# A change to a kernel

A Trainium2 kernel in raw Bass. Each change is traced through the code before it is run; then its result is given, and at the end why.

## The inputs

From the reference program:

~~~python
kernel_name = 'mk_audio_tower_d1_tok_aud1d256_r4_f6013a'
~~~

The reference program's inputs, by name, type and shape:

~~~text
x: float32 [16, 4000]
L0_attn_Wq: float32 [64, 512]
L0_attn_Wk: float32 [64, 512]
L0_attn_Wv: float32 [64, 512]
L0_attn_Wo: float32 [512, 64]
L0_ffn_sW1: float32 [64, 64]
L0_ffn_sb1: float32 [64]
L0_ffn_sW2: float32 [64, 128]
L0_ffn_sb2: float32 [128]
L0_ffn_sW3: float32 [128, 64]
L0_ffn_sb3: float32 [64]
L0_ffn_eW1: float32 [4, 64, 128]
L0_ffn_eb1: float32 [4, 128]
L0_ffn_eW2: float32 [4, 128, 64]
L0_ffn_eb2: float32 [4, 64]
L0_ffn_eW3: float32 [4, 64, 64]
L0_ffn_eb3: float32 [4, 64]
L0_ffn_gW: float32 [64, 4]
L0_ffn_gb: float32 [4]
~~~

## The kernel

This version passes the check below. Parts that the changes do not touch are left out, as marked.

~~~python
from contextlib import ExitStack
import numpy as np
import concourse.bass as bass
from concourse import mybir
ALU = mybir.AluOpType
ACT = mybir.ActivationFunctionType
F32 = mybir.dt.float32
F16 = mybir.dt.float16
I32 = mybir.dt.int32
AX_X = mybir.AxisListType.X
NB, NS = 16, 4000
UP, WIN = 4, 64
HOP = WIN // UP
NW = (UP * (NS - 1) + 1 - WIN) // WIN + 1
P = (NW + 1) // 2
TAP = 2 * HOP + 3
TAPS = 36
NBIN = WIN // 2 + 1
F, H, E = WIN, 8, 4
R = F // 2
NG = NB // 2
TB = 2 * P
TG = 2 * TB
QSCALE = 64.0
SCORE_SCALE = float(F) ** 0.5 / QSCALE
# ... lines 26 to 31 stand in the diff
    for name, n in sizes:
# ... lines 33 to 39 stand in the diff
                   ("b1", E + 1), ("b2", 3), ("gb", E), ("b3", 2 * F)])
NV = 4 * E + 2
KV = 72
def constants():
    a = -0.75
    cf = np.zeros((128, NCF), np.float32)
    for c in range(2):
        for i in range(HOP):
            for j in range(UP):
                for k in range(4):
# ... lines 50 to 58 stand in the diff
            cf[c * WIN + n, at + NBIN + k - 1] = 0.5 * np.sin(2 * np.pi * n * k / WIN)
    for r in range(4):
        at = CF["fold4"][0] + r * R
        for k in range(R):
            cf[k, at + k] += 1
            cf[R, at + k] -= 2 if k else 1
            if k:
                cf[F - k, at + k] += 1
    for c in range(2):
        for v in range(2, 4):
            cf[c * NV + v * E:c * NV + v * E + E, CF["minus_low"][0]] = -1
        cf[c * NV + 4 * E + 1, CF["minus_low"][0]] = -1
    ch = np.zeros((128, NCH), np.float16)
    ch[:, slice(*CH["ident"])] = np.eye(128)
    for pair in range(2):
        for c in range(2):
            for v in range(2):
                for e in range(2):
                    at = CH["spread"][0] + (2 * pair + c) * 128 + e * F
                    ch[c * NV + v * E + 2 * pair + e, at:at + F] = 1
    return cf, ch
def build(nc, x, cf_in, ch_in, wa_in, wf_in, out, y_dram):
    with ExitStack() as ctx:
        def sb(name, shape, dt=F32):
            return ctx.enter_context(nc.sbuf_tensor(name, shape, dt))
        def sem(name):
            return ctx.enter_context(nc.semaphore(name))
        cf = sb("cf", [128, NCF])
        ch = sb("ch", [128, NCH], F16)
        wa = sb("wa", [F, NWA])
        wf = sb("wf", [128, NWF])
        area = sb("area", [128, 3 * NB * P + 2 * NB * F])
        tapsT = area[:, 0:NB * P]
        poly = area[:, NB * P:2 * NB * P]
        gauss = area[:, 2 * NB * P:3 * NB * P]
        spec2 = area[0:P, 3 * NB * P:].rearrange("p (t f) -> p t f", f=F)
        H1 = area[:, 0:2 * (E + 1) * TG].rearrange("p (s e n) -> p s e n", s=2, e=E + 1)
        H2 = area[:, 2 * (E + 1) * TG:2 * (E + 4) * TG].rearrange("p (s k n) -> p s k n", s=2, k=3)
        square7 = sb("square7", [128, NB * P])
        mag = sb("mag", [P, NB * 2, NBIN + 1])
        masked = sb("masked", [P, NB * 2, NBIN])
        dist = sb("dist", [P, NB * 2, NBIN])
        tok = sb("tok", [P, NB * 2, F])
        norm = sb("norm", [P, 8, NB * 2])
        xn = sb("xn", [P, NB * 2, R])
# ... lines 104 to 110 stand in the diff
        scoreW = sb("scoreW", [128, H, 2, R], F16)
        scoreP = sb("scoreP", [128, 2, 4, R], F16)
        outW = sb("outW", [128, 2, F])
        XT = sb("XT", [128, 3, TG], F16)
        YP = sb("YP", [128, 2, 2, 2, TG], F16)
        YS = sb("YS", [128, 3, H, TG], F16)
        probs = sb("probs", [P, 3, 4, TB])
        ZS = sb("ZS", [128, 2, 2, TG])
        h2 = sb("h2", [P, NB * 2, F])
# ... lines 120 to 124 left out
        X2T = sb("X2T", [128, NG, TG], F16)
# ... lines 126 to 130 left out
        gt = sb("gt", [P, 5, NB, E])
        gs = sb("gs", [P, 8, NB])
        w16 = sb("w16", [P, NB, KV], F16)
        WT = sb("WT", [KV, NB, P], F16)
        H2r = sb("H2r", [128, 2, 2, TG])
        res = sb("res", [P, 2, 2, 2, F])
        ps = ctx.enter_context(nc.psum_tensor("ps", [128, 8, 512], F32))
        def half_bank(n, rows, tiles):
            return ps[0:rows, n, :].bitcast(F16)[:, 0:tiles * 128].rearrange("p (t n) -> p t n", t=tiles)
        ident16 = ch[:, slice(*CH["ident"])]
        interp_in, const_in, const16_in, attn_w_in, ffn_w_in = (
# ... lines 142 to 149 stand in the diff
                             "wout_mm", "wout_cp"))
        xn_pool = sem("xn_pool")
        xs0_done, xs_pool, half_set, square_done, rstd_done = (
            sem(s) for s in ("xs0_done", "xs_pool", "half_set", "square_done", "rstd_done"))
        xt_mm, xt_cp, y_mm, y_hi, y_lo = (sem(s) for s in ("xt_mm", "xt_cp", "y_mm", "y_hi", "y_lo"))
        y_out = [[sem(f"y_out{i}_{k}") for k in range(2)] for i in range(2)]
        y_in = [[sem(f"y_in{i}_{k}") for k in range(2)] for i in range(3)]
        yd_mm, yd_hi, yd_lo = (sem(s) for s in ("yd_mm", "yd_hi", "yd_lo"))
        s_mm, s_act, z_mm, z_cp = (sem(s) for s in ("s_mm", "s_act", "z_mm", "z_cp"))
        ao_mm, h2_done = (sem(s) for s in ("ao_mm", "h2_done"))
        mirrored, packed = sem("mirrored"), sem("packed")
        ln_dve, ln_pool, x2s_done, x2t_mm, x2t_cp = (sem(s) for s in ("ln_dve", "ln_pool", "x2s_done", "x2t_mm", "x2t_cp"))
        w1_split, gate_mm, gate_dve, gate_act, b3_hi = (
            sem(s) for s in ("w1_split", "gate_mm", "gate_dve", "gate_act", "b3_hi"))
        route_done, wt_mm, wt_cp = (sem(s) for s in ("route_done", "wt_mm", "wt_cp"))
        l1_mm, l1_act, l1_dve, l2_mm, l2_act = (sem(s) for s in ("l1_mm", "l1_act", "l1_dve", "l2_mm", "l2_act"))
        wb_mm, mix_done, l3_mm, res_done = (
            sem(s) for s in ("wb_mm", "mix_done", "l3_mm", "res_done"))
        out_done = [sem("out_done0"), sem("out_done1")]
# ... lines 169 to 174 stand in the diff
        def stage_read(eng, g, k):
            eng.wait_ge(y_in[g % 3][k], 64 * ((g - 1) // 3 + 1))
# ... lines 177 to 187 stand in the diff
                    stage_read(sp, g - 3, k)
                sp.wait_ge(y_lo, 2 * g + k - 1)
                sp.dma_start(y_dram[g % 3][:, :, k, :], YP[:, g % 2, :, k, :]).then_inc(y_out[g % 2][k], 16)
            def read_back(g, k):
                sp.wait_ge(y_out[g % 2][k], 16 * ((g + 1) // 2))
                if g >= 3:
                    sp.wait_ge(s_mm, 8 * (g - 3) + 4 * (k + 1))
                stage = y_dram[g % 3]
                for hl in range(2):
                    for copy in range(2):
                        row = 64 * hl + R * copy
                        src = bass.AP(stage.tensor, stage.offset + (2 * hl + k) * TG,
                                      [[4 * TG, R], [R * 4 * TG, 4], [1, TG]])
                        sp.dma_start(YS[row:row + R, g % 3, 4 * k:4 * k + 4, :], src).then_inc(y_in[g % 3][k], 16)
# ... lines 202 to 206 left out
            for g in range(NG):
                sp.wait_ge(res_done, g + 1)
                sp.dma_start(out[2 * g:2 * g + 2, 0:NW - 1, :].rearrange("b (p c) f -> p b (c f)", c=2),
                             res[0:P - 1, g % 2].rearrange("p b c f -> p b (c f)")).then_inc(out_done[g % 2], 16)
                sp.dma_start(out[2 * g:2 * g + 2, NW - 1, :].rearrange("(a b) f -> a b f", a=1),
                             res[P - 1:P, g % 2, :, 0, :]).then_inc(out_done[g % 2], 16)
            for k in range(2):
                sp.wait_ge(out_done[k], 32 * (NG // 2))
        @block.tensor
        def _(pe):
            mm = nc.tensor.matmul
            def keep_warm(count):
                for _ in range(count):
# ... lines 220 to 256 stand in the diff
                       wqT[k0:k0 + F, h // 2, :], wkT[k0:k0 + F, h // 2, :].unsqueeze(1).broadcast_to([F, 2, R]),
                       start=True, stop=True)
            t.then_inc(wprod_mm, 1)
            keep_warm(6)
            pe.wait_ge(wv_cp, 1)
            for h in range(H):
                at = R * (h % 4)
                t = mm(ps[at:at + R, 2, (h // 4) * F:(h // 4 + 1) * F], wvT[:, h, :],
                       wa[:, WA["o"][0] + h * F:WA["o"][0] + (h + 1) * F], start=True, stop=True)
            t.then_inc(wout_mm, 1)
            keep_warm(6)
            def x_transpose(g):
                if g == 0:
                    pe.wait_ge(xs0_done, 1)
                    pe.wait_ge(const16_in, 16)
# ... lines 272 to 281 left out
                xt = half_bank(7 if g else 1, 128, 4)
                for i in range(4):
                    for c in range(4):
                        t = nc.tensor.transpose(xt[R * c:R * c + R, i, 0:P], xs[:, 4 * g + i, R * (c % 2):R * (c % 2) + R],
                                                ident16[0:P, 0:P])
                t.then_inc(xt_mm, 1)
            def y_project(g, k):
                pe.wait_ge(xt_cp, g + 1)
                if g == 1:
                    pe.wait_ge(packed, 2)
                else:
                    pe.wait_ge(y_lo, 2 if g == 2 else 2 * g + k - 2)
                for i in range(4):
                    last = mm(ps[R * i:R * i + R, y_bank(g, k), 0:TG], scoreP[:, k, i, :], XT[:, g % 3, :],
                              start=True, stop=True)
                last.then_inc(y_mm, 1)
            def y_pair(p):
                if p == 0:
                    pe.wait_ge(xt_cp, 1)
                    pe.wait_ge(wprod_lo, 1)
                    pe.wait_ge(wout_cp, 1)
                slot = 4 * (p % 2) + 2 * (p // 2)
                mm(ps[:, PAIR_BANK[p], 0:TG], scoreW[:, slot:slot + 2].rearrange("p h r f -> p (h r f)"), XT[:, 0, :],
                   start=True, stop=True).then_inc(yd_mm, 1)
            def scores(n):
                g, t = divmod(n, 8)
                (bb, half), cj = unit_of[t // 2], t % 2
                if g >= 1 and cj == 0 and bb == 0:
                    stage_read(pe, g, half)
                if n >= 2:
                    pe.wait_ge(s_act, n - 1)
                if g == 0:
# ... lines 314 to 320 stand in the diff
                                          XT[F * j:F * j + F, 0, key:key + P],
                                          YS[F * j:F * j + F, 0, 2 * pair + hl, bb * TB:(bb + 1) * TB],
                                          start=(hl == 0), stop=(hl == 1))
                    last.then_inc(s_mm, 1)
                    return
                for j in range(2):
                    for c in range(4):
                        k0, k1 = R * c, min(R * c + R, P)
                        last = mm(ps[k0:k1, 2 * (n % 2) + j, 0:TG].rearrange("p (h n) -> p h n", h=2),
                                  XT[:, g % 3, (2 * bb + cj) * P + k0:(2 * bb + cj) * P + k1],
                                  YS[:, g % 3, 4 * half + 2 * j:4 * half + 2 * j + 2, bb * TB:(bb + 1) * TB],
                                  start=True, stop=True)
                last.then_inc(s_mm, 1)
            def mix(n):
                g, t = divmod(n, 8)
                u, cj = t // 2, t % 2
                bb, half = unit_of[u]
                keys = P - cj
                pe.wait_ge(s_act, n + 1)
# ... lines 340 to 348 stand in the diff
                              start=(cj == 0), stop=(cj == 1))
                last.then_inc(z_mm, 1)
            def attn_out(g):
                pe.wait_ge(z_cp, 4 * g + 4)
                for t in range(4):
                    for half in range(2):
                        for c in range(4):
                            q0, q1 = R * c, min(R * c + R, P)
                            last = mm(ps[q0:q1, 7, t * F:(t + 1) * F], ZS[:, g % 2, half, t * P + q0:t * P + q1],
                                      outW[:, half, :], start=(half == 0), stop=(half == 1))
                last.then_inc(ao_mm, 1)
            def x2_transpose(g):
# ... lines 361 to 365 left out
                for i in range(4):
                    for c in range(4):
                        last = nc.tensor.transpose(xt[R * c:R * c + R, i, 0:P], x2s[:, g % 2, i, R * c:R * c + R],
                                                   ident16[0:P, 0:P])
                last.then_inc(x2t_mm, 1)
            def gates(r):
                bank = 6 + r
# ... lines 373 to 376 left out
                for i in range(NB):
                    row = NB * r + i
                    last = mm(ps[0:P, bank, 2 * i * E:2 * (i + 1) * E],
                              X2T[:, row // 4, (row % 4) * P:(row % 4 + 1) * P],
                              wg[:].rearrange("p k e -> p (k e)"), start=True, stop=True)
                last.then_inc(gate_mm, 1)
            def routing_T(r):
                pe.wait_ge(route_done, r + 1)
                pe.wait_ge(w16_set, 1)
                wt = half_bank(6 + r, KV, 8)
                for b in range(8):
                    last = nc.tensor.transpose(wt[:, b, 0:P], w16[:, 8 * r + b, :], ident16[0:P, 0:P])
                last.then_inc(wt_mm, 1)
            x_transpose(0)
            for p in range(4):
                y_pair(p)
            x_transpose(1)
            for n in range(8 * NG):
                g, t = divmod(n, 8)
# ... lines 396 to 403 stand in the diff
                    y_project(2, n - 7)
                if t == (3 if g == 1 else 1) and 1 <= g < NG - 2:
                    x_transpose(g + 2)
                if t == (4 if g == 1 else 2) and 1 <= g < NG - 2:
                    y_project(g + 2, 0)
                if t == (5 if g == 1 else 4) and 1 <= g < NG - 2:
                    y_project(g + 2, 1)
# ... lines 411 to 422 left out
            def layer1(g, e):
# ... lines 424 to 430 left out
                for k, w in enumerate((w1h, w1l)):
                    for c in range(2):
                        if e < E:
                            last = mm(ps[F * c:F * c + F, n % 3, 0:TG], w[:, e * 128 + F * c:e * 128 + F * c + F],
                                      X2T[:, g, :], start=(k == 0), stop=(k == 1))
                        else:
                            last = mm(ps[F * c:F * c + F, n % 3, 0:TB].rearrange("p (b n) -> p b n", b=2),
# ... lines 438 to 441 left out
            def layer2(g, k):
                if g >= 1 and k == 0:
                    pe.wait_ge(l2_act, 3 * g)
                if k < 2:
# ... lines 446 to 448 left out
                    for j in range(2):
                        e = 2 * k + j
                        last = mm(ps[F * j:F * j + F, 3 + k, 0:TG],
                                  wf[:, WF["w2"][0] + e * F:WF["w2"][0] + (e + 1) * F], H1[:, g % 2, e, :],
                                  start=True, stop=True)
                else:
                    pe.wait_ge(l2_act, 3 * g + 2)
                    pe.wait_ge(l1_dve, 2 * g + 2)
                    for m in range(2):
                        for c in range(2):
                            at = WF["w2s"][0] + F * m
                            last = mm(ps[F * m:F * m + F, 3 + c, 0:TB], wf[F * c:F * c + F, at:at + F],
                                      H1[F * c:F * c + F, g % 2, E, 0:TB], start=True, stop=True)
                last.then_inc(l2_mm, 1)
            def spread(g, k):
# ... lines 464 to 468 left out
                for c in range(2):
                    for e in range(2):
                        at = CH["spread"][0] + (2 * k + c) * 128 + F * e
                        o = ps[F * e:F * e + F, 5, 0:TG].rearrange("p (b c n) -> p b c n", b=2, c=2)[:, :, c, :]
                        last = mm(o, ch[0:KV, at:at + F], WT[:, 2 * g:2 * g + 2, :], start=True, stop=True)
                last.then_inc(wb_mm, 1)
            def layer3(g):
# ... lines 476 to 479 left out
                for t in range(4):
                    b, c = divmod(t, 2)
                    for q0, q1 in ((0, F), (F, P)):
                        mm(ps[q0:q1, OUT_BANK[g], t * F:(t + 1) * F], WT[:, 2 * g + b, q0:q1], b3s[:, c * F:(c + 1) * F],
                           start=True, stop=False)
                    for k in range(3):
                        for q0, q1 in ((0, F), (F, P)):
                            last = mm(ps[q0:q1, OUT_BANK[g], t * F:(t + 1) * F],
# ... lines 488 to 533 left out
        def parts(rows):
            return xs[:, rows, 0:R], xs[:, rows, R:2 * R], xn[:, rows, :]
        dve1_at = {}
        gate_at = {}
        class Steps:
            def __init__(self, eng, s):
                self.eng, self.s, self.n = eng, s, 0
            def done(self, ins):
                ins.then_inc(self.s, 1)
                self.n += 1
                return self.n
            def wait(self, n=None):
                self.eng.wait_ge(self.s, self.n if n is None else n)
# ... lines 547 to 563 stand in the diff
            def peaks(rows):
                return mag[:, rows, NBIN:NBIN + 1].broadcast_to([P, rows.stop - rows.start, NBIN])
            def power(rows, q):
                dve.wait_ge(sq_done, q)
                dve1_at["power", rows.start] = st.done(
                    v.tensor_tensor(spec2[:, rows, 1:NBIN - 1], spec2[:, rows, 1:NBIN - 1],
                                    spec2[:, rows, NBIN:F], ALU.add))
            def over(rows):
                dve1_at["over", rows.start] = st.done(
                    v.scalar_tensor_tensor(masked[:, rows, :], peaks(rows), -ALPHA, mag[:, rows, 0:NBIN],
                                           ALU.mult, ALU.add))
            def distance(rows):
                st.wait(st.done(v.tensor_tensor(masked[:, rows, :], masked[:, rows, :], mag[:, rows, 0:NBIN], ALU.mult)))
                dve1_at["dist", rows.start] = st.done(
                    v.scalar_tensor_tensor(dist[:, rows, :], peaks(rows), -BETA, masked[:, rows, :],
                                           ALU.mult, ALU.add))
            power(first, 1)
            st.wait()
            dve1_at["peak"] = st.done(
                v.tensor_reduce(spec2[:, first, NBIN], spec2[:, first, 0:NBIN], AX_X, ALU.max))
            power(second, 2)
            power(rest, 4)
# ... lines 586 to 592 stand in the diff
            dve.wait_ge(act1, 3)
            distance(first)
            dve.wait_ge(act1, 4)
            distance(others)
            def soft_minimum(rows):
                st.wait()
                dve1_at["token", rows.start] = st.done(
                    v.tensor_tensor(tok[:, rows, 0:NBIN], masked[:, rows, :], dist[:, rows, :], ALU.subtract))
            def total(rows, of):
                st.wait()
                st.done(v.tensor_tensor(norm[:, 1, rows], of[:, rows, 0], of[:, rows, R], ALU.add))
                st.wait(st.done(v.tensor_reduce(norm[:, 0, rows], of[:, rows, 0:NBIN], AX_X, ALU.add)))
                st.done(v.scalar_tensor_tensor(norm[:, 2, rows], norm[:, 0, rows], 2.0, norm[:, 1, rows],
                                               ALU.mult, ALU.subtract))
            def centre(rows):
                st.wait()
                dve1_at["centred", rows.start] = st.done(
                    v.scalar_tensor_tensor(mag[:, rows, 0:NBIN], wide(2, rows, NBIN, norm), -1.0 / F,
                                           tok[:, rows, 0:NBIN], ALU.mult, ALU.add))
# ... lines 612 to 614 left out
            def variance(rows):
                st.wait()
                dve1_at["variance", rows.start] = st.done(
                    v.tensor_scalar(norm[:, 3, rows], norm[:, 2, rows], 1.0 / F, EPS, ALU.mult, ALU.add))
# ... lines 619 to 626 left out
            low = scoreW[F:128].rearrange("p (i s) r f -> p i (s r f)", i=2)
# ... lines 628 to 631 left out
            rows = slice(0, 4)
            dve.wait_ge(rstd_done, 1)
            st.wait(st.done(v.tensor_tensor(xn[:, rows, :], mag[:, rows, 0:R], wide(4, rows, R, norm), ALU.mult)))
# ... lines 635 to 637 left out
            def x_take(g):
                dve.wait_ge(xt_mm, g + 1)
                if g >= 3:
                    dve.wait_ge(s_mm, 8 * (g - 2))
                v.tensor_copy(XT[:, g % 3, :].rearrange("p (t n) -> p t n", t=4),
                              half_bank(7 if g else 1, 128, 4)[:, :, 0:P]).then_inc(xt_cp, 1)
            def y_take(g, k):
# ... lines 645 to 648 left out
                if g >= 2:
                    v.tensor_copy(YP[:, g % 2, 0, k, :], ps[:, y_bank(g, k), 0:TG]).then_inc(y_hi, 1)
                dve.wait_ge(y_hi, m + 1)
                v.tensor_tensor(YP[:, g % 2, 1, k, :], ps[:, y_bank(g, k), 0:TG], YP[:, g % 2, 0, k, :],
                                ALU.subtract).then_inc(y_lo, 1)
            def z_take(g, u):
                bb, half = unit_of[u]
# ... lines 656 to 658 left out
                v.tensor_copy(ZS[:, g % 2, half, bb * TB:(bb + 1) * TB],
                              ps[:, 4 + bb, half * TB:(half + 1) * TB]).then_inc(z_cp, 1)
            def add_attention(g):
                rows = slice(4 * g, 4 * g + 4)
                dve.wait_ge(ao_mm, g + 1)
                dve.wait_ge(mirrored, 2)
                v.scalar_tensor_tensor(h2[:, rows, :], ps[0:P, 7, 0:4 * F].rearrange("p (t f) -> p t f", f=F), 0.0,
                                       tok[:, rows, :], ALU.max, ALU.add).then_inc(h2_done, 1)
            def centre2(g):
                rows = slice(4 * g, 4 * g + 4)
                dve.wait_ge(h2_done, g + 1)
                v.tensor_reduce(lnst[:, 0, :], h2[:, rows, :], AX_X, ALU.add).then_inc(ln_dve, 1)
# ... lines 671 to 673 left out
                v.scalar_tensor_tensor(ln[:], lnst[:, 0, :].unsqueeze(2).broadcast_to([P, 4, F]), -1.0 / F,
                                       h2[:, rows, :], ALU.mult, ALU.add).then_inc(ln_dve, 1)
            def squares2(g):
                dve.wait_ge(ln_pool, 5 * g + 1)
                v.tensor_reduce(lnst[:, 2, :], lnsq[:], AX_X, ALU.add).then_inc(ln_dve, 1)
# ... lines 679 to 685 left out
            def per_token(row):
                return gs[:, row].unsqueeze(2).broadcast_to([P, NB, E])
            def gate_logits(r):
# ... lines 689 to 691 left out
                gb = wf[0:P, slice(*WF["gb"])].unsqueeze(1).broadcast_to([P, NB, E])
                step(v.tensor_reduce(gt[:, 0], ps[0:P, 6 + r, 0:2 * NB * E].rearrange("p (t k e) -> p t e k", k=2, e=E),
                                     AX_X, ALU.add))
                step(v.tensor_tensor(gt[:, 0], gt[:, 0], gb, ALU.add))
# ... lines 696 to 698 left out
            def gate_softmax(r):
# ... lines 700 to 702 left out
                gst.done(v.tensor_reduce(gs[:, 1], gt[:, 1], AX_X, ALU.add))
# ... lines 704 to 707 left out
            def count_wins(d):
                gst.wait()
                gst.done(v.tensor_tensor(gt[:, 0, :, 0:E - d], gt[:, 0, :, 0:E - d], gt[:, 1 + d, :, 0:E - d], ALU.add))
# ... lines 711 to 722 left out
            def gate_gap(r):
# ... lines 724 to 728 left out
                gst.done(v.tensor_reduce(gs[:, 4], gt[:, 4], AX_X, ALU.add))
                gate_at["gap", r] = gst.n
            def gate_rows(r):
# ... lines 732 to 734 left out
                step(v.tensor_tensor(gt[:, 0], gt[:, 2], gt[:, 3], ALU.add))
                wv = w16[:, 8 * r:8 * r + 8, 0:2 * NV].rearrange("p b (c v) -> p b c v", c=2)
                weight = gt[:, 0].rearrange("p (b c) e -> p b c e", c=2)
                for k in (0, 2 * E):
                    gst.done(v.tensor_copy(wv[:, :, :, k:k + E], weight))
                step(v.memset(wv[:, :, :, 4 * E:NV], 1.0))
                gst.done(v.tensor_tensor(wv[:, :, :, E:2 * E], weight, wv[:, :, :, 0:E], ALU.subtract))
                v.tensor_tensor(wv[:, :, :, 3 * E:4 * E], weight, wv[:, :, :, 0:E], ALU.subtract).then_inc(route_done, 1)
# ... lines 743 to 760 stand in the diff
            variance(third)
            y_take(1, 1)
            z_take(0, 0)
            soft_minimum(later)
            total(later, tok)
            z_take(0, 1)
            centre(later)
            x_take(2)
# ... lines 769 to 776 left out
            x_take(3)
# ... lines 778 to 783 left out
            for g in range(2, NG):
                z_take(g - 1, 3)
                if g + 2 < NG:
                    x_take(g + 2)
# ... lines 788 to 813 left out
            def relu1(g, e):
# ... lines 815 to 818 left out
                wide1 = TG if e < E else TB
                v.tensor_scalar(H1[:, g % 2, e, 0:wide1], ps[:, n % 3, 0:wide1],
                                wf[:, WF["b1"][0] + e:WF["b1"][0] + e + 1],
                                0.0, ALU.add, ALU.max).then_inc(l1_dve, 1)
            def weigh(g, k):
# ... lines 824 to 827 left out
                v.tensor_tensor(H2[:, g % 2, k, :], H2r[:, g % 2, k, :], ps[:, 5, 0:TG], ALU.mult).then_inc(mix_done, 1)
            def finish(g):
# ... lines 830 to 832 left out
                v.tensor_tensor(res[:, g % 2].rearrange("p b c f -> p (b c) f"),
                                ps[0:P, OUT_BANK[g], 0:4 * F].rearrange("p (t f) -> p t f", f=F),
                                h2[:, 4 * g:4 * g + 4, :], ALU.add).then_inc(res_done, 1)
# ... lines 836 to 869 left out
                if g == 2:
                    gate_wins_far(1)
                if g == 3:
                    routing_take(1)
        @block.scalar
        def _(act):
# ... lines 876 to 899 stand in the diff
            fn(mag[:, others, 0:NBIN], spec2[:, others, 0:NBIN], ACT.Sqrt).then_inc(act1, 1)
            def mask(rows):
                act.wait_ge(dve1, dve1_at["over", rows.start])
                fn(masked[:, rows, :], masked[:, rows, :], ACT.Sigmoid).then_inc(act1, 1)
            def distance_plus(rows):
                act.wait_ge(dve1, dve1_at["dist", rows.start])
                fn(dist[:, rows, :], dist[:, rows, :], ACT.Exp).then_inc(idle_set, 1)
                act.wait_ge(idle_set, 2 if rows == first else 3)
# ... lines 908 to 914 stand in the diff
            act.wait_ge(vfold_mm, 1)
            fn(wvT[:].rearrange("p h n -> p (h n)"), ps[0:F, 3, 0:H * R], ACT.Copy).then_inc(wv_cp, 1)
# ... lines 917 to 933 stand in the diff
                fn(gt[:, 2], gt[:, 0], ACT.Sigmoid, scale=-1.0).then_inc(gate_act, 1)
            def gap_sigmoids(r):
                act.wait_ge(gate_dve, gate_at["gap", r])
                fn(gs[:, 5], gs[:, 4], ACT.Sigmoid).then_inc(gate_act, 1)
                fn(gs[:, 6], gs[:, 4], ACT.Sigmoid, scale=-1.0).then_inc(gate_act, 1)
            for n in range(8 * NG):
                act.wait_ge(s_mm, n + 1)
                if n >= 3:
# ... lines 942 to 949 stand in the diff
                if n == 8 * (NG - 2) + 4:
                    gate_sigmoids(0)
                if n == 8 * (NG - 1) + 7:
                    gap_sigmoids(0)
            def relu1(g, e):
                n = (E + 1) * g + e
# ... lines 956 to 958 left out
                fn(H1[:, g % 2, e, :], ps[:, n % 3, 0:TG], ACT.Relu,
                   bias=wf[:, WF["b1"][0] + e:WF["b1"][0] + e + 1]).then_inc(l1_act, 1)
            def relu2(g, k):
# ... lines 962 to 965 left out
                if k < 2:
                    dst, src = H2r[:, g % 2, k, :], ps[:, 3 + k, 0:TG]
                else:
                    dst = H2[:, g % 2, 2, :].rearrange("p (b c n) -> p c b n", b=2, c=2)
                    src = ps[:, 3:5, 0:TB].rearrange("p c (b n) -> p c b n", b=2)
                fn(dst, src, ACT.Relu,
                   bias=wf[:, WF["b2"][0] + k:WF["b2"][0] + k + 1]).then_inc(l2_act, 1)
# ... lines 973 to 978 left out
                        relu1(g + 1, k)
                    if g == 1 and k == 2:
                        gate_sigmoids(1)
                    if g == 3 and k == 1:
                        gap_sigmoids(1)
        @block.gpsimd
# ... lines 985 to 994 stand in the diff
                v.tensor_tensor(norm[:, 4, rows], norm[:, 3, rows], half_neg[0:P, rows],
                                ALU.pow).then_inc(rstd_done, 1)
            def split_rows(g):
                rows = slice(4 * g, 4 * g + 4)
                pool.wait_ge(rstd_done, min(g + 1, 5))
                v.tensor_tensor(xn[:, rows, :], mag[:, rows, 0:R],
                                norm[:, 4, rows].unsqueeze(2).broadcast_to([P, 4, R]), ALU.mult).then_inc(xn_pool, 1)
# ... lines 1002 to 1006 left out
            def norm2(g):
# ... lines 1008 to 1010 left out
                v.tensor_scalar(lnst[:, 3, :], lnst[:, 2, :], 1.0 / F, EPS, ALU.mult, ALU.add).then_inc(ln_pool, 1)
# ... lines 1012 to 1023 left out
            inverse_deviation(slice(0, 4), first)
            inverse_deviation(slice(4, 8), first)
            split_rows(1)
            pool.wait_ge(wprod_lo, 1)
            for k in range(2):
                v.tensor_copy(scoreP[:, k].rearrange("p (j i) r -> p i j r", i=2),
                              scoreW[:, :, 0, :].rearrange("p (i a j) r -> p i a j r", i=2, a=2)[:, :, k]).then_inc(packed, 1)
# ... lines 1031 to 1034 left out
            b3 = wf[0:KV, slice(*WF["b3"])]
            v.tensor_copy(b3h[:], b3).then_inc(b3_hi, 1)
            pool.wait_ge(b3_hi, 1)
            v.tensor_scalar(b3h[:], b3h[:], cf[0:KV, slice(*CF["minus_low"])], None, ALU.mult).then_inc(b3_hi, 1)
            pool.wait_ge(b3_hi, 2)
            v.tensor_tensor(b3s[:], b3h[:], b3, ALU.add).then_inc(w1_split, 1)
# ... lines 1041 to 1044 left out
            inverse_deviation(slice(8, 12), third)
            split_rows(2)
            inverse_deviation(slice(12, 16), third)
            split_rows(3)
            inverse_deviation(later, later)
            for rows in (slice(0, 16), later):
# ... lines 1051 to 1059 left out
def kernel(**inputs):
# ... lines 1061 to 1065 left out
    wo = a["L0_attn_Wo"].reshape(F, H * F)
    by_head = [a["L0_attn_W" + c].reshape(F, F, H).transpose(0, 2, 1).reshape(F, H * F) for c in "qkv"]
    wa = np.concatenate([*by_head, wo], axis=1)
    wf = np.zeros((128, NWF), f32)
    def put(name, at, rows, block):
        c0 = WF[name][0] + at
        wf[rows:rows + block.shape[0], c0:c0 + block.shape[1]] = block
    for half in range(2):
        for e in range(E):
            put("w1", e * 128, half * F, ffn["eW1"][e])
        put("w1", E * 128, half * F, ffn["sW1"])
        put("gate", 0, half * F, ffn["gW"])
# ... lines 1078 to 1085 left out
    for c in range(2):
        put("b1", E, c * F, ffn["sb1"][:, None])
    put("b2", 2, 0, ffn["sb2"][:, None])
    put("gb", 0, 0, np.broadcast_to(ffn["gb"][None, :], (128, E)))
    last_bias = stacked((ffn["eb3"], 4), (ffn["sb3"][None, :], 2))
    for c in range(2):
        put("b3", c * F, c * NV, last_bias)
# ... lines 1093 to 1098 stand in the diff
              "wa_in": np.ascontiguousarray(wa), "wf_in": wf}
    nc = bacc.Bacc("TRN2", target_bir_lowering=False, num_devices=1)
    aps = [nc.dram_tensor(n, v.shape, mybir.dt.from_np(v.dtype), kind="ExternalInput").ap() for n, v in arrays.items()]
    out = nc.dram_tensor("tower_out", (NB, NW, F), F32, kind="ExternalOutput").ap()
    y_stage = [nc.dram_tensor(f"y_stage{i}", (128, 2, 2, TG), F16, kind="Internal").ap() for i in range(3)]
    build(nc, *aps, out, y_stage)
    r = run_bass_kernel_spmd(nc, [arrays], core_ids=[0])
    return r.results[0]["tower_out"]
~~~

## The check

Each version is built for the chip and then run in the instruction-level simulator with its race detector on. The run must end, and the outputs must be finite and agree with the reference within bounds. A version can fail by a data race, a semaphore race, a deadlock, NaN or inf, wrong values, a read of memory that it has not written, or a refusal by the build. The simulator fills memory that was never written with NaN and refuses most reads of bytes that still belong to an earlier tile.

## Change 1, to the kernel above

~~~diff
--- before.py
+++ after.py
@@ -26,6 +26,7 @@
 ALPHA, BETA = 0.12, 0.9
 PAIR_BANK = (2, 3, 4, 5)
 EPS = 1e-5
+OFFSET = 0.3
 OUT_BANK = (NG - 1) * (6,) + (7,)
 def columns(sizes):
     at, out = 0, {}
@@ -33,7 +34,7 @@
         out[name] = (at, at + n)
         at += n
     return out, at
-CF, NCF = columns([("interp", 128), ("dft", 128), ("fold4", 128), ("minus_low", 1)])
+CF, NCF = columns([("interp", 128), ("dft", F), ("fold4", 128), ("minus_low", 1)])
 CH, NCH = columns([("ident", 128), ("spread", 4 * 128)])
 WA, NWA = columns([("q", H * F), ("k", H * F), ("v", H * F), ("o", H * F)])
 WF, NWF = columns([("w1", E * 128 + F), ("gate", E), ("w2", E * F), ("w2s", 128), ("w3", 3 * F),
@@ -50,9 +51,10 @@
                     t = abs(j / UP - (k - 1))
                     w = ((a + 2) * t - (a + 3)) * t * t + 1 if t <= 1 else ((a * t - 5 * a) * t + 8 * a) * t - 4 * a
                     cf[c * HOP + i + k, CF["interp"][0] + c * WIN + UP * i + j] += w
+    cf[TAP, slice(*CF["interp"])] = OFFSET
     n = np.arange(WIN)
     for c in range(2):
-        at = CF["dft"][0] + c * WIN
+        at = CF["dft"][0]
         for k in range(NBIN):
             cf[c * WIN + n, at + k] = 0.5 * np.cos(2 * np.pi * n * k / WIN)
         for k in range(1, NBIN - 1):
@@ -104,7 +106,7 @@
         xs = sb("xs", [P, NB * 2, 2 * R], F16)
         half_neg = sb("half_neg", [128, 2 * NB])
         warm = sb("warm", [128, 128], F16)
-        idle = sb("idle", [1, 3])
+        idle = sb("idle", [1, 2])
         wqT = sb("wqT", [128, H // 2, 128])
         wkT = sb("wkT", [128, H // 2, R])
         wvT = sb("wvT", [F, H, R])
@@ -142,8 +144,8 @@
             sem(s) for s in ("interp_in", "const_in", "const16_in", "attn_w_in", "ffn_w_in"))
         taps_in = [sem(f"taps_in{q}") for q in range(2)]
         w16_set = sem("w16_set")
-        warm_set, idle_set, pad_set, pad_pool, interp_mm, gsq_done, gauss_done, poly_done, sum_done = (
-            sem(s) for s in ("warm_set", "idle_set", "pad_set", "pad_pool", "interp_mm", "gsq_done", "gauss_done", "poly_done", "sum_done"))
+        warm_set, idle_set, pad_set, pad_pool, interp_mm, gsq_done, gauss_done, poly_done, sum_done, sum_pool = (
+            sem(s) for s in ("warm_set", "idle_set", "pad_set", "pad_pool", "interp_mm", "gsq_done", "gauss_done", "poly_done", "sum_done", "sum_pool"))
         dft_mm, sq_done, act1, dve1 = (sem(s) for s in ("dft_mm", "sq_done", "act1", "dve1"))
         wfold_mm, vfold_mm, wq_cp, wk_cp, wv_cp, wprod_mm, wprod_hi, wprod_lo, wout_mm, wout_cp = (
             sem(s) for s in ("wfold_mm", "vfold_mm", "wq_cp", "wk_cp", "wv_cp", "wprod_mm", "wprod_hi", "wprod_lo",
@@ -169,6 +171,7 @@
         block = ctx.enter_context(nc.Block())
         first, others, third, later = slice(0, 8), slice(8, 2 * NB), slice(8, 16), slice(16, 2 * NB)
         second, rest = slice(8, 16), slice(16, 2 * NB)
+        batch0, batch1, both = slice(0, TB), slice(TB, TG), slice(0, TG)
         unit_of = [(bb, half) for half in range(2) for bb in range(2)]
         def y_bank(g, k):
             return 7 if k == 1 and g in (1, 2) else 6
@@ -177,11 +180,12 @@
         @block.sync
         def _(sp):
             for i, cols in enumerate((slice(0, 4 * P), slice(4 * P, NB * P))):
-                sp.wait_ge(pad_set, i + 1)
                 if i:
+                    sp.wait_ge(pad_set, 1)
                     sp.wait_ge(pad_pool, 1)
                 sp.dma_start(tapsT[0:TAPS, cols], x[:, cols]).then_inc(taps_in[i], 16)
             sp.dma_start(wa[:], wa_in).then_inc(attn_w_in, 16)
+            sp.dma_start(ch[:], ch_in).then_inc(const16_in, 16)
             sp.dma_start(wf[:], wf_in).then_inc(ffn_w_in, 16)
             def send(g, k):
                 if g >= 4:
@@ -220,37 +224,47 @@
                     mm(ps[:, 0, :].rearrange("p (a n) -> p a n", a=4), warm[:],
                        warm[:].unsqueeze(1).broadcast_to([128, 4, 128]), start=True, stop=True)
             pe.wait_ge(warm_set, 1)
-            keep_warm(8)
+            keep_warm(6)
             pe.wait_ge(interp_in, 16)
             for q in range(4):
                 if q < 2:
                     pe.wait_ge(taps_in[q], 16)
-                mm(ps[:, 4 + q, 0:4 * P], cf[:, slice(*CF["interp"])], tapsT[:, 4 * q * P:4 * (q + 1) * P],
+                rows = TAPS if q == 0 else 128
+                mm(ps[:, 4 + q, 0:4 * P], cf[0:rows, slice(*CF["interp"])], tapsT[0:rows, 4 * q * P:4 * (q + 1) * P],
                    start=True, stop=True).then_inc(interp_mm, 1)
             pe.wait_ge(const_in, 16)
             for q in range(4):
-                pe.wait_ge(sum_done, q + 1)
+                if q < 3:
+                    pe.wait_ge(sum_pool, q + 1)
+                else:
+                    pe.wait_ge(sum_done, 1)
+                if q >= 2:
+                    pe.wait_ge(poly_done, 2 * q - 2)
                 for i in range(4):
                     b = 4 * q + i
-                    t = mm(ps[0:P, q, i * 128:(i + 1) * 128], poly[:, b * P:(b + 1) * P], cf[:, slice(*CF["dft"])],
-                           start=True, stop=True)
+                    for c in range(2):
+                        k0 = WIN * c
+                        t = mm(ps[0:P, 2 * q + c, i * F:(i + 1) * F], poly[k0:k0 + WIN, b * P:(b + 1) * P],
+                               cf[k0:k0 + WIN, slice(*CF["dft"])], start=True, stop=True)
                 t.then_inc(dft_mm, 1)
             pe.wait_ge(attn_w_in, 16)
             fold4 = cf[0:F, slice(*CF["fold4"])]
+            pe.wait_ge(sq_done, 1)
             for p in range(H // 2):
-                mm(ps[:, 4, p * 128:(p + 1) * 128], wa[:, WA["q"][0] + p * 128:WA["q"][0] + (p + 1) * 128], fold4,
+                mm(ps[:, 0, p * 128:(p + 1) * 128], wa[:, WA["q"][0] + p * 128:WA["q"][0] + (p + 1) * 128], fold4,
                    start=True, stop=True)
             for p in range(H // 2):
-                t = mm(ps[:, 5, p * R:(p + 1) * R], wa[:, WA["k"][0] + p * 128:WA["k"][0] + (p + 1) * 128],
+                t = mm(ps[:, 1, p * R:(p + 1) * R], wa[:, WA["k"][0] + p * 128:WA["k"][0] + (p + 1) * 128],
                        fold4[:, 0:R], start=True, stop=True)
             t.then_inc(wfold_mm, 1)
-            pe.wait_ge(sq_done, 4)
+            pe.wait_ge(sq_done, 2)
             for h in range(H):
                 t = mm(ps[0:F, 3, h * R:(h + 1) * R], wa[:, WA["v"][0] + h * F:WA["v"][0] + (h + 1) * F],
                        fold4[:, 0:R], start=True, stop=True)
             t.then_inc(vfold_mm, 1)
             pe.wait_ge(wq_cp, 1)
             pe.wait_ge(wk_cp, 1)
+            pe.wait_ge(sq_done, 4)
             for h in range(H):
                 k0 = F * (h % 2)
                 t = mm(ps[:, 6 + h % 2, (h // 2) * F:(h // 2 + 1) * F].rearrange("p (r f) -> p r f", r=2),
@@ -314,7 +328,7 @@
                     key = (2 * bb + cj) * P
                     for i in range(2):
                         pair = 2 * half + i
-                        pe.wait_ge(yd_lo, pair + 1)
+                        pe.wait_ge(yd_lo, 5 + i if half else 4 if n >= 1 else 1 + i)
                         for hl in range(2):
                             for j in range(2):
                                 last = mm(ps[0:P, 2 * (n % 2) + j, i * TB:(i + 1) * TB],
@@ -340,9 +354,9 @@
                 if cj == 0 and 4 * g + u >= 2:
                     pe.wait_ge(z_cp, 4 * g + u - 1)
                 if n == 0:
-                    pe.wait_ge(yd_lo, 3)
+                    pe.wait_ge(yd_lo, 5)
                 if n == 2:
-                    pe.wait_ge(yd_lo, 4)
+                    pe.wait_ge(yd_lo, 6)
                 for hh in range(4):
                     last = mm(ps[R * hh:R * hh + R, 4 + bb, half * TB:(half + 1) * TB],
                               xn[0:keys, 4 * g + 2 * bb + cj, :], probs[0:keys, n % 3, hh, :],
@@ -396,8 +410,9 @@
                 scores(n)
                 if n >= 2:
                     mix(n - 2)
-                if n in (0, 1):
-                    y_project(1, n)
+                if n == 1:
+                    y_project(1, 0)
+                    y_project(1, 1)
                 if n == 6:
                     x_transpose(2)
                 if n in (7, 8):
@@ -547,17 +562,15 @@
         @block.vector
         def _(dve):
             v = nc.vector
-            for cols in (slice(0, 4 * P), slice(4 * P, 8 * P)):
-                v.memset(tapsT[:, cols], 0.0).then_inc(pad_set, 1)
+            v.memset(tapsT[:, 4 * P:10 * P], 0.0).then_inc(pad_set, 1)
             for q in range(4):
                 cols = slice(4 * q * P, 4 * (q + 1) * P)
                 dve.wait_ge(gsq_done, q + 1)
                 v.scalar_tensor_tensor(poly[:, cols], ps[:, 4 + q, 0:4 * P], 4.0, square7[:, cols],
                                        ALU.mult, ALU.add).then_inc(poly_done, 1)
-                dve.wait_ge(poly_done, q + 1)
-                dve.wait_ge(gauss_done, q + 1)
-                v.scalar_tensor_tensor(poly[:, cols], poly[:, cols], 1.2, gauss[:, cols],
-                                       ALU.add, ALU.add).then_inc(sum_done, 1)
+            dve.wait_ge(poly_done, 4)
+            dve.wait_ge(gauss_done, 4)
+            v.tensor_tensor(poly[:, 12 * P:], poly[:, 12 * P:], gauss[:, 12 * P:], ALU.add).then_inc(sum_done, 1)
             st = Steps(dve, dve1)
             def wide(row, rows, n, of):
                 return of[:, row, rows].unsqueeze(2).broadcast_to([P, rows.stop - rows.start, n])
@@ -586,7 +599,7 @@
             dve.wait_ge(act1, 1)
             over(first)
             dve.wait_ge(wfold_mm, 1)
-            v.tensor_copy(wqT[:].rearrange("p a n -> p (a n)"), ps[:, 4, :]).then_inc(wq_cp, 1)
+            v.tensor_copy(wqT[:].rearrange("p a n -> p (a n)"), ps[:, 0, :]).then_inc(wq_cp, 1)
             dve.wait_ge(act1, 2)
             st.wait(st.done(v.tensor_reduce(mag[:, others, NBIN], mag[:, others, 0:NBIN], AX_X, ALU.max)))
             over(others)
@@ -743,18 +756,20 @@
             def routing_take(r):
                 dve.wait_ge(wt_mm, r + 1)
                 v.tensor_copy(WT[:, 8 * r:8 * r + 8, :], half_bank(6 + r, KV, 8)[:, :, 0:P]).then_inc(wt_cp, 1)
-            def pair_low(p):
-                dve.wait_ge(yd_hi, p + 1)
-                v.tensor_tensor(YS[:, 0, 2 * p + 1, :], ps[:, PAIR_BANK[p], 0:TG], YS[:, 0, 2 * p, :],
+            def pair_low(i, p, cols):
+                dve.wait_ge(yd_hi, i + 1)
+                v.tensor_tensor(YS[:, 0, 2 * p + 1, cols], ps[:, PAIR_BANK[p], cols], YS[:, 0, 2 * p, cols],
                                 ALU.subtract).then_inc(yd_lo, 1)
             x_take(0)
             total(third, tok)
+            pair_low(0, 0, batch0)
+            pair_low(1, 1, batch0)
+            pair_low(2, 0, batch1)
+            pair_low(3, 1, batch1)
+            x_take(1)
+            pair_low(4, 2, both)
             centre(third)
-            pair_low(0)
-            pair_low(1)
-            x_take(1)
-            pair_low(2)
-            pair_low(3)
+            pair_low(5, 3, both)
             square(third)
             y_take(1, 0)
             total(third, masked)
@@ -876,24 +891,20 @@
             n_interp = CF["interp"][1]
             act.dma_start(cf[:, 0:n_interp], cf_in[:, 0:n_interp]).then_inc(interp_in, 16)
             act.dma_start(cf[:, n_interp:], cf_in[:, n_interp:]).then_inc(const_in, 16)
-            act.dma_start(ch[:], ch_in).then_inc(const16_in, 16)
             fn = nc.scalar.activation
             for q in range(4):
                 cols = slice(4 * q * P, 4 * (q + 1) * P)
                 act.wait_ge(interp_mm, q + 1)
-                fn(square7[:, cols], ps[:, 4 + q, 0:4 * P], ACT.Square, bias=-0.7).then_inc(gsq_done, 1)
+                fn(square7[:, cols], ps[:, 4 + q, 0:4 * P], ACT.Square, bias=-0.7 - OFFSET).then_inc(gsq_done, 1)
                 act.wait_ge(gsq_done, q + 1)
                 fn(gauss[:, cols], square7[:, cols], ACT.Exp, scale=-0.5).then_inc(gauss_done, 1)
             def spectrum_square(q):
                 act.wait_ge(dft_mm, q + 1)
-                fn(spec2[:, 8 * q:8 * q + 8, :], ps[0:P, q, :].rearrange("p (t f) -> p t f", f=F),
+                fn(spec2[:, 8 * q:8 * q + 8, :].rearrange("p (b c) f -> p b c f", c=2),
+                   ps[0:P, 2 * q:2 * q + 2, 0:4 * F].rearrange("p c (b f) -> p b c f", f=F),
                    ACT.Square).then_inc(sq_done, 1)
-            spectrum_square(0)
-            spectrum_square(1)
-            act.wait_ge(idle_set, 1)
-            fn(idle[:, 1:2], idle[:, 0:1], ACT.Sqrt)
-            spectrum_square(2)
-            spectrum_square(3)
+            for q in range(4):
+                spectrum_square(q)
             act.wait_ge(dve1, dve1_at["peak"])
             fn(mag[:, first, :], spec2[:, first, 0:NBIN + 1], ACT.Sqrt).then_inc(act1, 1)
             act.wait_ge(dve1, dve1_at["power", rest.start])
@@ -908,7 +919,7 @@
                 fn(dist[:, rows, :], dist[:, rows, :], ACT.Ln, bias=1.0).then_inc(act1, 1)
             mask(first)
             act.wait_ge(wfold_mm, 1)
-            fn(wkT[:].rearrange("p a n -> p (a n)"), ps[:, 5, 0:H // 2 * R], ACT.Copy).then_inc(wk_cp, 1)
+            fn(wkT[:].rearrange("p a n -> p (a n)"), ps[:, 1, 0:H // 2 * R], ACT.Copy).then_inc(wk_cp, 1)
             mask(others)
             distance_plus(first)
             distance_plus(others)
@@ -917,17 +928,20 @@
             act.wait_ge(wprod_mm, 1)
             fn(scoreW[:].rearrange("p (i s) r f -> p i (s r f)", i=2), ps[:, 6:8, 0:4 * F],
                ACT.Copy, scale=QSCALE).then_inc(wprod_hi, 1)
-            fn(idle[:, 2:3], idle[:, 0:1], ACT.Sigmoid)
+            act.wait_ge(idle_set, 1)
+            fn(idle[:, 1:2], idle[:, 0:1], ACT.Sigmoid)
             act.wait_ge(wout_mm, 1)
             fn(outW[:].rearrange("p a f -> p (a f)"), ps[:, 2, 0:2 * F], ACT.Copy).then_inc(wout_cp, 1)
             def second_high(k):
                 act.wait_ge(y_mm, k + 1)
                 fn(YP[:, 1, 0, k, :], ps[:, y_bank(1, k), 0:TG], ACT.Copy).then_inc(y_hi, 1)
-            def pair_high(p):
+            def pair_high(p, cols):
                 act.wait_ge(yd_mm, p + 1)
-                fn(YS[:, 0, 2 * p, :], ps[:, PAIR_BANK[p], 0:TG], ACT.Copy).then_inc(yd_hi, 1)
-            for p in range(4):
-                pair_high(p)
+                fn(YS[:, 0, 2 * p, cols], ps[:, PAIR_BANK[p], cols], ACT.Copy).then_inc(yd_hi, 1)
+            for cols in (batch0, batch1):
+                for p in range(2):
+                    pair_high(p, cols)
+            pair_high(2, both)
             def gate_sigmoids(r):
                 act.wait_ge(gate_dve, gate_at["logits", r])
                 fn(gt[:, 1], gt[:, 0], ACT.Sigmoid).then_inc(gate_act, 1)
@@ -942,8 +956,10 @@
                     act.wait_ge(z_mm, n - 2)
                 fn(probs[:, n % 3].rearrange("p (j h) n -> p j (h n)", j=2), ps[0:P, 2 * (n % 2):2 * (n % 2) + 2, 0:TG],
                    ACT.Sigmoid, scale=SCORE_SCALE).then_inc(s_act, 1)
-                if n in (0, 1):
-                    second_high(n)
+                if n == 0:
+                    pair_high(3, both)
+                if n in (1, 2):
+                    second_high(n - 1)
                 if n == 6:
                     act.wait_ge(dve1, dve1_at["centred", later.start])
                     fn(masked[:, later, :], mag[:, later, 0:NBIN], ACT.Square).then_inc(square_done, 1)
@@ -985,10 +1001,15 @@
         def _(pool):
             v = nc.gpsimd
             v.memset(warm[:], 0.0).then_inc(warm_set, 1)
-            v.memset(tapsT[:, 8 * P:NB * P], 0.0).then_inc(pad_pool, 1)
+            v.memset(tapsT[:, 10 * P:NB * P], 0.0).then_inc(pad_pool, 1)
             v.memset(half_neg[:], -0.5).then_inc(half_set, 1)
             v.memset(idle[:], 0.0).then_inc(idle_set, 1)
             v.memset(w16[:, :, 2 * NV:KV], 0.0).then_inc(w16_set, 1)
+            for q in range(3):
+                cols = slice(4 * q * P, 4 * (q + 1) * P)
+                pool.wait_ge(poly_done, q + 1)
+                pool.wait_ge(gauss_done, q + 1)
+                v.tensor_tensor(poly[:, cols], poly[:, cols], gauss[:, cols], ALU.add).then_inc(sum_pool, 1)
             pool.wait_ge(half_set, 1)
             def inverse_deviation(rows, of):
                 pool.wait_ge(dve1, dve1_at["variance", of.start])
@@ -1093,6 +1114,7 @@
     cf, ch = constants()
     padded = np.pad(a["x"], ((0, 0), (1, 2 * HOP)), mode="edge")
     taps = np.zeros((TAPS, NB, P), f32)
+    taps[TAP] = 1.0
     for s in range(TAP):
         taps[s] = padded[:, s:s + 2 * HOP * P:2 * HOP]
     arrays = {"x_in": taps.reshape(TAPS, NB * P), "cf_in": cf, "ch_in": ch,
~~~

### Trace

1. Hunks in order.
- `OFFSET = 0.3`.
- `dft` shrinks to F=64 columns, and both row halves share them.
- `cf[TAP, interp] = OFFSET`.
- `idle` becomes [1,2]. `sum_pool` is new. `batch0/batch1/both` are column slices.
- SP: the first taps DMA loses its wait, and the `ch` load moves here.
- PE: 6 warm matmuls; interp K is 36 for q=0; DFT is split into K=64 halves on banks 2q+c; wfold moves to banks 0/1; new `sq_done` waits.
- Scores/mix: new `yd_lo` thresholds. `y_project(1,0)` moves to n=1, where `(1,1)` already was.
- DVE: one memset, the sum only for q=3, six `pair_low` calls.
- ACT: bias -1.0, regrouped squares, no Sqrt warm-up, five `pair_high` calls before the loop and one inside, `second_high` at n=1,2.
- Pool: memset from 10P, sums for q=0..2.
- Host: `taps[TAP] = 1.0`.

2. Sizes: NW=249, P=125, TB=250, TG=500, TAP=35, TAPS=36, NBIN=33. Does row 35 collide with interpolation weights? The highest weight row is 16+15+3=34, and host taps fill s=0..34. Row 35 is therefore free in both and lies inside the 36-row DMA. Interp yields x+0.3. The Square bias -1.0 gives (x-0.7)², and 4(x+0.3) supplies the old 1.2. The arithmetic agrees.

3. Is unwritten tapsT read? Columns 0:500 get only rows 0:36, and q=0 uses `rows = TAPS` on both operands. Columns 500:1250 are zeroed by DVE and 1250:2000 by Pool. The second DMA waits `pad_set` 1 and `pad_pool` 1, and PE waits `taps_in[1]` before q=1. q=2,3 follow on PE. Every byte read has a writer ordered before it.

4. Sum chain. DVE writes poly block q and increments `poly_done`. Pool waits `poly_done` q+1 and `gauss_done` q+1, adds in place in SBUF, and increments `sum_pool` (1,2,3). DVE waits 4 and 4 for columns 1500:2000, then `sum_done` 1. PE waits `sum_pool` 1,2,3 and then `sum_done` 1. Pool touches no PSUM, and the blocks are disjoint.

5. DFT banks: q=0 uses 0,1; q=1 uses 2,3; q=2 uses 4,5; q=3 uses 6,7. Banks 4..7 held interp blocks 0..3. For q=2 the wait is `poly_done` 2 and for q=3 it is 4. DVE reached each only after `gsq_done`, so the ACT reads are over too. The two K=64 row tiles could run together. The Trainium skill's PSUM page forbids different row tiles in one bank at once; c selects a separate bank, which answers that. Columns reach 4·64=256 within a bank.

6. Does the square keep the token order? Source (c,b,f) is viewed as b,c,f, and the destination row is 8q+2b+c. The old column was i·128+c·64, giving 8q+2i+c as well. Cos takes 33 columns and sin 31, making 64, and both row halves hold the same table. Token order is kept.

7. Bank reuse after DFT. wfold writes 0,1 after `sq_done` 1; vfold bank 3 after 2; wprod 6,7 after 4; wout bank 2 later still. The next `keep_warm` writes bank 0, which DVE now copies to wqT. It comes after wprod, which waited `wq_cp`. Bank 1 is likewise released by `wk_cp` before `x_transpose(0)`. Both h parities of wprod use different banks for row tiles 0 and 64.

8. Is `idle_set` ambiguous after its first wait was removed? Pool adds 1 and the Exps add 1 each. At the wait for 2, Exp two has not issued, so both other increments are needed; the wait for 3 needs all. Moreover Pool's idle memset precedes its sums, which PE and then `dft_mm` carry to ACT before any Exp. The later wait for 1 is already satisfied. `idle[:, 1:2]` fits shape [1,2].

9. `ch` on SP: the queue waits only for early memsets, and `x_transpose(0)` waits `const16_in` 16.

10. Pair order. ACT: i=0 (p0,b0), 1 (p1,b0), 2 (p0,b1), 3 (p1,b1), 4 (p2), 5 (p3, after sigmoid 0). DVE uses the same i, p and columns with `yd_hi` i+1. Scores n=0 wait 1 then 2, read batch 0 and write banks 0,1. n=1 waits 4 and writes banks 2,3, whose six-part readers for p0,p1 are then finished. n=2,3 read batch 1 under 4. Half 1 (n=4..7) waits 5 and 6. `mix(0)` overwrites bank 4 after 5 (p2 done), and `mix(2)` bank 5 after 6. The thresholds fit.

11. Correction to step 10: p0 and p1 have four readers on each engine pair in total, not six; the threshold 4 still covers all.

12. Can ACT and DVE read one bank together? ACT op 2 reads bank 2 columns 250:500 with only `yd_mm` 1. `pair_low(0)` reads bank 2 columns 0:250 after `yd_hi` 1. Nothing orders them, nor op 3 against `pair_low(1)` on bank 3. The Trainium skill's PSUM page says ACT and VectorE reads of one bank and quadrant at the same time collide on the chip, reads against reads included. No bytes are written by either, so values and ordinary read/write races are untouched. Whether the check's detector counts two reads as a bank conflict is not shown. This stays open as the main risk.

13. Deadlock? PE n=1: `scores(1)` needs `yd_lo` 4, whose `yd_hi` 4 comes before ACT's loop. `y_project` needs `xt_cp` 2, and `x_take(1)` follows `pair_low(3)`. `packed` comes from Pool, whose added sums depend only on early work. ACT n=1 waits `s_mm` 2 and then `y_mm` 1, both issued by PE at n=1. ACT n=2 needs `s_mm` 3, and `scores(2)` needs `s_act` 1 and again `yd_lo` 4. DVE `pair_low(5)` needs `yd_hi` 6, given after sigmoid 0, whose scores need `yd_lo` 2. `mix(0)` needs 5, which precedes that. `z_take(0,0)` follows both `y_take`s, and the printed waits in this part contain no cycle.

14. `y_project(1,0)` writes bank 6, freed by `wprod_lo`; `(1,1)` writes bank 7, freed by `xt_cp` 2. `second_high` reads them under `y_mm` 1 and 2, and DVE subtracts under `y_hi`.

15. Weighing: every write-against-access pair met is closed. The riskiest write is that of banks 2,3 by `scores(1)`, closed by `4 if n >= 1`. The read-read overlap of step 12 is a chip hazard that could be reported as a bank conflict, but it changes no byte and is a possibility, not a certainty. The forecast is a pass, with B as the alternative.

Verdict before the run: it passes the check (chance of passing: 60 in 100).

### Result

The version failed with a data race.

~~~text
PsumBankConflict: PSUM bank conflict (core 0): DVE READ(ps) and the earlier Activation READ(ps) both use PSUM bank 2, partitions 0-31, and nothing orders them: the earlier instruction is Activation instruction #30 and engine DVE is only synchronized with Activation instructions through #28.
Prior Instruction I-3338 : ACT Activation wait:S[yd_mm]>=1 out=[dt.float16@YS_set+250:[[12000, 128], [1, 250]]] in=[dt.float32@ps_set+1274:[[4096, 128], [1, 250]], 0, 1, 0] func=ActivationFunctionType.Copy  update:S[yd_hi]++1
Current Instruction I-2725 : DVE TensorTensor wait:S[yd_hi]>=1 out=[dt.float16@YS_set+500:[[12000, 128], [1, 250]]] in=[dt.float32@ps_set+1024:[[4096, 128], [1, 250]], dt.float16@YS_set:[[12000, 128], [1, 250]]] op=AluOpType.subtract  update:S[yd_lo]++1
Prior Instruction Traceback:
  File 
~~~

## Trying a fix

Step 12 found it: Activation #30, input offset 1274, is the p0 `batch1` copy; DVE's input starts at 1024, synchronized only through #28. Bank 3 repeats it. Each `batch1` copy must wait for that bank's `batch0` subtraction; waiting in `pair_low` instead would hold up the first batch.

~~~diff
--- before.py
+++ after.py
@@ -941,4 +941,6 @@
             for cols in (batch0, batch1):
                 for p in range(2):
+                    if cols is batch1:
+                        act.wait_ge(yd_lo, p + 1)
                     pair_high(p, cols)
             pair_high(2, both)
~~~

`yd_lo` 1 and 2 mark the bank 2 and bank 3 `batch0` subtractions done, so each later Activation read of that bank is ordered after them. `pair_low(2)` and `pair_low(3)` already follow their copies. New risk is a cycle, but those subtractions need only `yd_hi` 1 and 2, both issued earlier. Banks 4 and 5 have one copy each. A hidden fault in left-out lines remains the main doubt. Chance of passing: 85 in 100.

The patched version passed the check.

In the passing run the check reports no unordered pair on banks 2 and 3; the patched version was not run on a chip. It is a cure: it adds the two missing orders and keeps the split into batches. It gives up overlapping each `batch1` copy with that bank's first subtraction. "need only `yd_hi` 1 and 2" is incomplete: on DVE, `x_take(0)` and `total(third, tok)` come first, neither needing those copies.

## Why change 1 failed

The Trainium skill's PSUM page decides it: two engines in one bank × quadrant must be ordered, reads against reads and disjoint columns included. Before the change each pair had its own bank, and ACT read it once before `yd_hi`, so DVE's subtraction came after ACT's only read of that pair. Each pair still has its own bank, but pairs 0 and 1 are now copied in two parts, and the first subtraction waits only for the first copy. A chip is at risk whenever the reads overlap: the page measures `PSUM_COLLISION`, status 1004 and mostly wrong read data.

The trace in hindsight. Step 12 found the bank 2 pair and also the bank 3 one, then left them open: "Whether the check's detector counts two reads as a bank conflict is not shown." The check as printed does not name PSUM bank conflicts, so that sentence was true, but the page cited in that step includes reads against reads. An unordered pair of that kind, already found, was ground to forecast a failure. "No bytes are written by either, so values and ordinary read/write races are untouched" was false as to values on the chip: the page says colliding reads mostly return wrong data. Both instructions also write, to disjoint parts of `YS`; it is only the bank that neither writes.

Step 15 then called the fault "a possibility, not a certainty". Overlap in time is a possibility, but that nothing orders the two reads is certain from the code. Its "it changes no byte" repeats the error of step 12.

Step 10 wrote "six-part readers"; step 11 made it four, which is right as four copies on ACT and four subtractions on DVE over banks 2 and 3. The `yd_lo` thresholds in step 10 hold for PE's writes after the reads, but they are waits on PE and do not order ACT's `batch1` copies against DVE's `batch0` subtractions. The patched version makes ACT wait on the same semaphore.

To carry over. When two engines access one PSUM bank in the same 32-partition quadrant, check that every such pair of accesses is ordered. Where a bank is handed over in column parts, this includes the first engine's next read against the second engine's read of the earlier part. Disjoint columns and read-only access do not excuse the pair.
